# A change to a kernel

A Trainium2 kernel in raw Bass. Each change is traced through the code before it is run; then its result is given, and at the end why.

## The inputs

From the reference program:

~~~python
kernel_name = 'mk_macaron_d1_jaxref_r8_69cd41'
~~~

The reference program's inputs, by name, type and shape:

~~~text
L0_attn_hidden: float32 [8, 512, 128]
L0_attn_W_ctrl: float32 [128, 864]
L0_attn_b_ctrl: float32 [864]
L0_attn_W_block: float32 [64, 2, 2]
L0_attn_qconv_w: float32 [128, 4]
L0_attn_kconv_w: float32 [128, 4]
L0_attn_vconv_w: float32 [128, 4]
L0_attn_rms_m_w: float32 [8]
L0_attn_rms_v_w: float32 [128]
L0_attn_W_out: float32 [256, 128]
L0_attn_b_out: float32 [128]
L0_ffn_router_w: float32 [8, 128]
L0_ffn_gate_w: float32 [8, 512, 128]
L0_ffn_up_w: float32 [8, 512, 128]
L0_ffn_down_w: float32 [8, 128, 512]
~~~

## The kernel

This version passes the check below. Parts that the changes do not touch are left out, as marked.

~~~python
from contextlib import ExitStack
import numpy as np
import concourse.bass as bass
from concourse import mybir
P = 128
B, S, D = 8, 512, 128
H, HD, KT = 16, 8, 4
E, I = 8, 512
CH = I // P
NB = S // P
TILES = NB * B
TOP_K = 2
TOK = TILES * P
SLOT_TILES = TOK * TOP_K // P + E
R = 8
# ... lines 16 to 21 stand in the diff
    [0, D, D // 2, D, D, D, D, H, H, D]).tolist()
PAIR_ROWS = 5
HEAD_ROWS = 3 * HD + 2
FIRST = PAIR_ROWS * NPAIR + D
SECOND = HEAD_ROWS * H
QKV = 3 * D
CK = 4
NC = P // CK
SEG = 8
NG = P // SEG
L_BU = 0
L_BC = L_BU + 2
L_BANG = L_BC + 2
# ... lines 35 to 41 stand in the diff
L_IOTA = L_PAIR + 2
L_TOK = L_IOTA + P
L_TRI = L_TOK + TILES
L_TAPS = L_TRI + P
L_END = L_TAPS + P
# ... lines 47 to 59 left out
U32 = mybir.dt.uint32
I32 = mybir.dt.int32
AX = mybir.AxisListType
ds = bass.ds
RING_CREDIT = 2
ROWS_CREDIT = R
X_CREDIT, UP_CREDIT, SILU_CREDIT, H_CREDIT, TURN_CREDIT, HT_CREDIT, DOWN_CREDIT, EO_CREDIT = 1, 2, 2, 2, 2, 2, 2, 1
# ... lines 67 to 73 stand in the diff
RING_ROUTER2 = RING_ATT + NB * BLOCK_USES
def over(ap, axis, n):
    a = ap.unsqueeze(axis)
    shape = list(a.shape)
    shape[axis] = n
    return a.broadcast_to(shape)
class Chain:
    def __init__(self, eng, sem):
        self.eng, self.sem, self.base, self.k, self.saved = eng, sem, 0, 0, []
    def link(self, ins):
        ins.then_inc(self.sem, 1)
        self.k += 1
        self.eng.wait_ge(self.sem, self.base + self.k)
    def restart(self):
        self.eng.sem_clear(self.sem)
        self.base, self.k = 0, 0
    def mark(self, ins):
        ins.then_inc(self.sem, 1)
        self.k += 1
        return self.k
    def reached(self, k):
        self.eng.wait_ge(self.sem, k)
    def enter(self, i, per):
        self.saved.append((self.base, self.k))
        self.base, self.k = self.base + self.k + i * per, 0
    def leave(self, rounds, per):
        assert self.k == per, (self.k, per)
        self.base, k = self.saved.pop()
        self.k = k + rounds * per
def macaron_kernel(nc, hidden, w_first, w_second, taps, tap_rows_in, bias_second, lane_consts, w_mem, w_vec, router_wt, gate_wt, up_wt, down_wt, out):
    ctx = ExitStack()
    with ctx:
        def sb(name, shape):
            return ctx.enter_context(nc.sbuf_tensor(name, shape, F32))
        def sem(name):
            return ctx.enter_context(nc.semaphore(name))
        X = sb("X", [P, TILES, D])
        first_w = sb("first_w", [P, FIRST])
        second_w = sb("second_w", [P, KT, SECOND])
# ... lines 113 to 119 stand in the diff
        ident = lc[:, L_ID:L_ID + P]
        ones = sb("ones", [P, P])
        arena = sb("arena", [P, ARENA])
        class Space:
            def __init__(self, at):
                self.at = at
            def take(self, size):
                self.at += size
                assert self.at <= ARENA, self.at
                return arena[:, self.at - size:self.at]
        ffn = Space(0)
# ... lines 131 to 133 left out
        rows = ffn.take(R * D).rearrange("p (r d) -> p r d", d=D)
        xsT = ffn.take(2 * P).rearrange("p (k t) -> p k t", k=2)
        silu = ffn.take(2 * I).rearrange("p (k t) -> p k t", k=2)
# ... lines 137 to 143 stand in the diff
        region = att.take(B * C_OG)
        pair_rows = region[:, 0:PAIR_ROWS * B * NPAIR].rearrange("p (r b m) -> p r b m", b=B, m=NPAIR)
        head_rows = region[:, PAIR_ROWS * B * NPAIR:].rearrange("p (r b h) -> p r b h", b=B, h=H)
# ... lines 147 to 159 left out
        cos_a = pre.take(BB * P)
        sq = score[:, 0:B * D].rearrange("p (b d) -> p b d", d=D)
        qk_sq = score[:, 0:2 * HD * P].rearrange("p (s i t) -> p s i t", s=2, i=HD)
# ... lines 163 to 176 stand in the diff
        q_state = att.take(P * HD).rearrange("p (t i) -> p t i", i=HD)
        kk = att.take(3 * (P + 1) + 1)
        qk = att.take(CK * P).rearrange("p (d t) -> p d t", d=CK)
        delta = att.take(P * HD).rearrange("p (t j) -> p t j", j=HD)
        rot = att.take(4 * BB * P).rearrange("p (r c n t) -> p r c n t", r=2, c=2, n=BB)
        run = att.take(SEG * 6 * BB * NG).rearrange("p (l r c n) -> p l r c n", l=SEG, r=2, c=3)
# ... lines 183 to 188 stand in the diff
        decay4 = sb("decay4", [P, NC])
        beta = sb("beta", [P, P])
        norms = sb("norms", [P, 2, P])
        vec = sb("vec", [P, NG + 1, 2 * BB])
        vec_ss = sb("vec_ss", [P, B])
        rv = sb("rv", [P, B])
# ... lines 195 to 198 left out
        stats = sb("stats", [P, 4, B])
        tok_w = sb("tok_w", [P, TOP_K, TILES])
        place = sb("place", [P, 3, TOP_K, TILES])
# ... lines 202 to 208 stand in the diff
        gate_ps = ctx.enter_context(nc.psum_tensor("gate_ps", [P, 2, I], F32))
        up_ps = ctx.enter_context(nc.psum_tensor("up_ps", [P, 2, I], F32))
        xt_ps = ctx.enter_context(nc.psum_tensor("xt_ps", [P, 4 * P], F32))
        eo_ps = ctx.enter_context(nc.psum_tensor("eo_ps", [P, 4 * P], F32))
        turn = ctx.enter_context(nc.psum_tensor("turn", [P, 2, 4 * P], F32))
        x_in, c_in, w_in, e_in, x_out = sem("x_in"), sem("c_in"), sem("w_in"), sem("e_in"), sem("x_out")
        consts_ready = sem("consts_ready")
        dve_step, pool_step = sem("dve_step"), sem("pool_step")
        centered, squared, var_ready, std_ready, xn_ready = (
            sem(n) for n in ("centered", "squared", "var_ready", "std_ready", "xn_ready"))
        turned, turn_free = sem("turned"), sem("turn_free")
        xnT_ready = sem("xnT_ready")
        logits_ready, shifted, exps_ready, colsums_ready, tokw_ready = (
            sem(n) for n in ("logits_ready", "shifted", "exps_ready", "colsums_ready", "tokw_ready"))
        sums_seen = sem("sums_seen")
        masks_ready, prefix_ready, onehot_ready, onehot_used, token_of_ready, slots_ready = (
            sem(n) for n in ("masks_ready", "prefix_ready", "onehot_ready", "onehot_used", "token_of_ready",
                             "slots_ready"))
        x_turned, xsT_ready, gate_ready, up_ready, silu_ready, h_ready, h_turned, hT_ready, down_done, eo_ready = (
            sem(n) for n in ("x_turned", "xsT_ready", "gate_ready", "up_ready", "silu_ready", "h_ready", "h_turned",
                             "hT_ready", "down_done", "eo_ready"))
        xn_stored = sem("xn_stored")
        rows_in = [sem(f"rows_in{k}") for k in range(R)]
        eo_stored = [sem(f"eo_stored{k}") for k in range(STORES)]
        rows_added, group_done = sem("rows_added"), sem("group_done")
        att_free, ctrl_ready, og_biased, gate_sig = (
            sem(n) for n in ("att_free", "ctrl_ready", "og_biased", "gate_sig"))
        ang_reduced, sincos_ready, qk_squared, qk_ssq, qk_std, pre_done = (
            sem(n) for n in ("ang_reduced", "sincos_ready", "qk_squared", "qk_ssq", "qk_std", "pre_done"))
        halo_ready, pairs_used, vec_ready, vec_squared, chain_done = (
# ... lines 239 to 247 stand in the diff
        x_src = hidden.rearrange("b (n t) d -> t n b d", t=P)
        res = out.rearrange("b (n t) d -> t n b d", t=P)
        @block.sync
        def _(sp):
            def load_experts():
                sp.dma_start(gate_w, gate_wt).then_inc(e_in, 16)
                sp.dma_start(up_w, up_wt).then_inc(e_in, 16)
                sp.dma_start(down_w, down_wt).then_inc(e_in, 16)
            sp.dma_start(lc[:, :], lane_consts).then_inc(c_in, 16)
            sp.dma_start(rout_w[:, :], router_wt).then_inc(c_in, 16)
            for n in range(NB):
                sp.dma_start(X[:, n * B:(n + 1) * B, :], x_src[:, n]).then_inc(x_in, 16)
            load_experts()
            sp.dma_start(first_w[:, :], w_first).then_inc(w_in, 16)
            sp.dma_start(second_w[:, :, :], taps).then_inc(w_in, 16)
# ... lines 263 to 269 stand in the diff
                    sp.wait_ge(xn_ready, 2 * NB * phase + n + 1)
                    sp.dma_start(xn_dram[n * B * P:(n + 1) * B * P, :].rearrange("(b t) d -> t b d", t=P),
                                 xn[:, :, :]).then_inc(xn_stored, 16)
                with sp.Fori(0, GATHER_LOOPS) as i:
                    for k in range(R):
                        sp.wait_ge(eo_ready, phase * SLOT_TILES + i * R + k + 1 + EO_CREDIT)
# ... lines 276 to 278 left out
            sp.wait_ge(att_free, NB + 1)
            load_experts()
            experts(1)
            for g in range(ADD_LOOPS):
                sp.wait_ge(group_done, ADD_LOOPS + g + 1)
                n, b0 = g * ADD_TILES // B, g * ADD_TILES % B
                sp.dma_start(res[:, n, b0:b0 + ADD_TILES],
                             X[:, g * ADD_TILES:(g + 1) * ADD_TILES, :]).then_inc(x_out, 16)
            sp.wait_ge(x_out, 16 * ADD_LOOPS)
        @block.tensor
        def _(pe):
            def bank(u):
                return turn[:, u % 2, :]
            def ln_turns(u, layer):
                pe.wait_ge(xn_ready, layer + 1)
                for half in range(2):
                    pe.wait_ge(turn_free, u[0] + half + 1)
# ... lines 296 to 298 left out
                    last.then_inc(turned, 1)
            def router(u0, layer0, phase):
                with pe.Fori(0, NB) as n:
                    ln_turns((u0 + 4 * n, u0), layer0 + n)
                    pe.wait_ge(xnT_ready, 2 * (layer0 + n + 1))
                    for half in range(2):
                        pe.wait_ge(turn_free, u0 + 4 * n + 2 + half + 1)
# ... lines 306 to 308 left out
                        last.then_inc(turned, 1)
                u = u0 + 4 * NB
                pe.wait_ge(turn_free, u + 1)
                pe.wait_ge(masks_ready, phase + 1)
                masks = router_tmp[:, 5].rearrange("p m e -> p (m e)")
                pe.matmul(turn[:, u % 2, 0:TILES * E], lc[:, L_TRI:L_TRI + P], masks, start=True, stop=True)
                pe.matmul(turn[:, u % 2, TILES * E:2 * TILES * E], ones[:, :], masks,
                          start=True, stop=True).then_inc(turned, 1)
                u += 1
                pe.wait_ge(turn_free, u + 1)
                pe.wait_ge(colsums_ready, phase + 1)
                pe.matmul(turn[:, u % 2, 0:2 * E], ones[:, :], sums[:, 0, :],
# ... lines 321 to 338 stand in the diff
                pe.wait_ge(e_in, 48 * (phase + 1))
                pe.wait_ge(slots_ready, phase + 1)
                pe.wait_ge(turn_free, phase * (RING_ROUTER2 - RING_ROUTER1) + ROUTER_USES + RING_CREDIT)
                def turn_rows(i, k):
                    pe.wait_ge(rows_in[k % R], 16 * (phase * (GATHER_LOOPS + ADD_LOOPS) + i + k // R + 1))
                    pe.wait_ge(xsT_ready, j0 + i * R + k + X_CREDIT)
                    pe.transpose(xt_ps[:, 0:P], rows[:, k % R, :], ident).then_inc(x_turned, 1)
# ... lines 346 to 391 left out
            def stage(n, U):
                par = (RING_ATT + STAGE_USES) % 2
# ... lines 394 to 412 left out
                def lane_group(u, cols):
                    pe.wait_ge(turn_free, U + u + 1)
                    for k, col in enumerate(cols):
                        last = pe.transpose(turn[0:P, (par + u) % 2, k * P:(k + 1) * P], col, ident)
                    last.then_inc(turned, 1)
# ... lines 418 to 430 left out
            def project(n, U):
                par = RING_ATT % 2
                u = 0
                pe.wait_ge(vec_squared, n + 1)
                for half in range(2):
                    pe.wait_ge(turn_free, U + u + 1)
                    for k in range(2):
                        for c in range(2):
                            last = pe.matmul(turn[:, (par + u) % 2, 2 * k:2 * k + 2],
                                             vec_sq[:, c * BB + 2 * half + k, :],
# ... lines 441 to 462 stand in the diff
                    project(n, RING_ATT + 2 * STAGE_USES + n * BLOCK_USES)
                project(NB - 1, RING_ATT + STAGE_USES + (NB - 1) * BLOCK_USES)
            pe.wait_ge(c_in, 32)
# ... lines 466 to 472 left out
        def _(act):
            def ln_part(layer, n8):
                act.wait_ge(centered, layer + 1)
                act.activation(sq, xn[:, :, :], ACT.Square).then_inc(squared, 1)
                act.wait_ge(var_ready, layer + 1)
                act.activation(stats[:, 1, :], stats[:, 0, :], ACT.Sqrt, bias=eps_ln,
                               scale=1.0 / D).then_inc(std_ready, 1)
            def router(u0, layer0, phase):
                with act.Fori(0, NB) as n:
                    ln_part(layer0 + n, None)
                    for half in range(2):
                        act.wait_ge(turned, u0 + 4 * n + half + 1)
                        act.activation(xnT[:, 4 * half:4 * half + 4, KT - 1:],
                                       turn[:, (u0 + half) % 2, :].rearrange("p (b t) -> p b t", t=P),
                                       ACT.Copy).then_inc(xnT_ready, 1)
                        act.wait_ge(xnT_ready, 2 * (layer0 + n) + half + 1)
                        act.sem_inc(turn_free, 1)
                    for half in range(2):
                        act.wait_ge(turned, u0 + 4 * n + 2 + half + 1)
# ... lines 492 to 525 left out
            def src(par, u, k0, k1):
                return turn[:, (par + u) % 2, k0 * P:k1 * P]
            def stage(n, U, first=False):
                par = RING_ATT % 2
# ... lines 530 to 539 left out
                for b in range(B):
                    for half in range(2):
                        act.wait_ge(turned, U + 2 + 2 * b + half + 1)
                        ps = turn[:, (par + half) % 2, :]
# ... lines 544 to 576 left out
                for c in range(2):
                    act.wait_ge(turned, U + u + 1)
                    act.activation(upd[:, c * BB * P:(c + 1) * BB * P], src(par, u, 0, 4), ACT.Sigmoid,
                                   bias=lc[:, L_BU + c:L_BU + c + 1]).then_inc(turn_free, 1)
                    u += 1
                for c in range(2):
                    act.wait_ge(turned, U + u + 1)
                    act.activation(cand[:, c * BB * P:(c + 1) * BB * P], src(par, u, 0, 4), ACT.Silu,
                                   bias=lc[:, L_BC + c:L_BC + c + 1]).then_inc(turn_free, 1)
                    u += 1
            def prepare(n):
                act.wait_ge(att_free, n + 1)
                act.activation(qk_sq, qkv[:, 0:2], ACT.Square).then_inc(qk_squared, 1)
# ... lines 590 to 595 left out
                act.activation(norms[:, :, :], norms[:, :, :], ACT.Sqrt, bias=eps_norm).then_inc(qk_std, 1)
            def read_out(n, U):
                par = RING_ATT % 2
                u = 0
                act.wait_ge(vec_ready, n + 1)
                act.activation(vec_sq, vec_cut, ACT.Square, scale=VEC_DOWN).then_inc(vec_squared, 1)
                for half in range(2):
                    act.wait_ge(turned, U + u + 1)
                    act.activation(vec_ss[:, 4 * half:4 * half + 4], src(par, u, 0, 4)[:, 0:4], ACT.Copy)
                    act.activation(rv[:, 4 * half:4 * half + 4], src(par, u, 0, 4)[:, 0:4], ACT.Sqrt, bias=eps_vec,
                                   scale=1.0 / D).then_inc(vstd_ready, 1)
# ... lines 607 to 627 stand in the diff
                stage(0, RING_ATT, first=True)
                with act.Fori(0, NB - 1) as n:
                    prepare(n)
# ... lines 631 to 635 left out
            act.wait_ge(c_in, 32)
# ... lines 637 to 643 left out
        def _(dve):
            chain = Chain(dve, dve_step)
            link = chain.link
            def layernorm(layer, x_block, stored=None):
# ... lines 648 to 651 left out
                dve.tensor_tensor(xn[:, :, :], x_block, over(stats[:, 2, :], 2, D), ALU.subtract).then_inc(centered, 1)
                dve.wait_ge(squared, layer + 1)
                dve.tensor_reduce(stats[:, 0, :], sq, AX.X, ALU.add).then_inc(var_ready, 1)
# ... lines 655 to 657 left out
            def router(u0, layer0, phase):
# ... lines 659 to 665 left out
                lg, z, ex, m1, m2, both, z2, w, before, whole, pos, ping, tmp = (router_tmp[:, k] for k in range(13))
# ... lines 667 to 694 left out
                src, dst = whole, ping
                step = 1
                while step < TILES:
                    dve.tensor_copy(dst[:, 0:step, :], src[:, 0:step, :])
                    link(dve.tensor_tensor(dst[:, step:, :], src[:, step:, :], src[:, 0:TILES - step, :], ALU.add))
                    src, dst = dst, (tmp if dst is ping else ping)
                    step *= 2
                link(dve.tensor_tensor(pos, pos, src, ALU.add))
                dve.wait_ge(turn_free, u0 + 4 * NB + 2 + RING_CREDIT)
                cnt, tot = sums[:, 1, E:2 * E], sums[:, 1, 0:E]
                need, first, acc, _ = (base_tile[:, k, :] for k in range(4))
# ... lines 706 to 721 left out
                num, tile, row = (place[:, k] for k in range(3))
                link(dve.tensor_scalar(tile, num, P / 2 - 0.5, 1.0 / P, ALU.subtract, ALU.mult))
                link(dve.tensor_scalar(tile, tile, ROUND, None, ALU.add))
                link(dve.tensor_scalar(tile, tile, ROUND, None, ALU.subtract))
# ... lines 726 to 744 stand in the diff
                    dve.wait_ge(x_turned, j0 + i * R + k + 1 + ROWS_CREDIT)
                    dve.wait_ge(up_ready, j0 + i * R + k + 1)
                    dve.tensor_copy(xsT[:, k % 2, :], xt_ps[:, 0:P]).then_inc(xsT_ready, 1)
# ... lines 748 to 789 left out
            def by_step(a):
                if len(a.shape) == 2:
                    return a.rearrange("p (c r) -> p c r", r=CK)
                return a.rearrange("p (c r) x -> p c r x", r=CK)
            def before_recurrence(n):
# ... lines 795 to 823 left out
                kn_c, qn_c, kb_c, z_c, ke_c, qs_c = (by_step(a) for a in (kn, qn, kb, z, kb_end, q_state))
# ... lines 825 to 872 left out
                dve.sem_inc(pre_done, 1)
            def recurrence(n):
                z_c, ke_c, de_c = (by_step(a) for a in (z, kb_end, delta))
# ... lines 876 to 879 left out
                for c in range(NC):
# ... lines 881 to 889 left out
                    reached(k)
                    link(dve.tensor_tensor(
# ... lines 892 to 921 stand in the diff
                dve.sem_inc(att_free, 1)
            def attention():
                block_layernorm(0)
                with dve.Fori(0, NB - 1) as n:
                    chain.restart()
# ... lines 927 to 937 stand in the diff
            for e in range(E):
                dve.memset(order[:, e:e + 1], float(E - e))
            dve.memset(states[:, 0, :], 0.0)
            dve.memset(decay[:, :, :], 1.0)
# ... lines 942 to 948 stand in the diff
            dve.sem_inc(rows_added, ROWS_CREDIT)
            dve.sem_inc(xsT_ready, X_CREDIT)
            dve.sem_inc(up_ready, UP_CREDIT)
            dve.sem_inc(silu_ready, SILU_CREDIT)
            dve.sem_inc(h_ready, H_CREDIT)
            dve.sem_inc(h_turned, TURN_CREDIT)
# ... lines 955 to 976 stand in the diff
            router(RING_ROUTER2, 2 * NB, 1)
            experts(1)
        @block.gpsimd
        def _(pool):
            chain = Chain(pool, pool_step)
            link = chain.link
            link(pool.memset(vec[:, 0, :], 0.0))
            def gathers(phase):
                loops0 = phase * (GATHER_LOOPS + ADD_LOOPS)
                pool.wait_ge(token_of_ready, phase + 1)
# ... lines 987 to 1022 stand in the diff
                pool.nop(nofuse=True)
                n_t = BB * P
# ... lines 1025 to 1041 left out
                pool.sem_inc(pairs_used, 1)
# ... lines 1043 to 1076 left out
                pool.wait_ge(att_free, n + 1)
                pool.nop(nofuse=True)
                for k in range(2):
                    last = pool.tensor_scalar(
                        vec_cut[:, k * BB:(k + 1) * BB, :].rearrange("p n (g l) -> p (n g) l", l=SEG),
                        halves[0][:, k * n_t:(k + 1) * n_t].rearrange("p (l m) -> p m l", l=SEG),
                        VEC_CUT, -VEC_CUT, ALU.min, ALU.max)
# ... lines 1084 to 1105 stand in the diff
                read_terms(n)
            gathers(1)
def lane_constants(x):
    bc = x["L0_attn_b_ctrl"]
    lc = np.zeros((P, L_END), np.float32)
    lanes_bp = lambda a: np.tile(a, (2, 1))
    lc[:, L_BU:L_BC] = lanes_bp(bc[C_UG:C_ANG].reshape(NPAIR, 2))
    lc[:, L_BC:L_BANG] = lanes_bp(bc[C_CAND:C_Q].reshape(NPAIR, 2))
# ... lines 1114 to 1120 stand in the diff
    lc[:, L_PAIR:L_IOTA] = np.repeat(np.eye(2, dtype=np.float32), NPAIR, axis=0)
    lc[:, L_IOTA:L_TOK] = np.arange(P)
    lc[:, L_TOK:L_TRI] = np.arange(TOK).reshape(TILES, P).T
# ... lines 1124 to 1130 left out
                           by_head(C_Q), by_head(C_K), by_head(C_V), np.arange(C_A, C_OG)])
def kernel(**inputs):
    import concourse.bacc as bacc
# ... lines 1134 to 1148 stand in the diff
    arrays = {
        "hidden": x["L0_attn_hidden"],
        "w_first": w_ctrl[:, :FIRST],
        "w_second": w_ctrl[:, FIRST:],
        "taps": np.broadcast_to(taps, (P, KT, SECOND)),
# ... lines 1154 to 1160 stand in the diff
        "up_wt": x["L0_ffn_up_w"].transpose(2, 0, 1),
        "down_wt": x["L0_ffn_down_w"].reshape(E, D, CH, P).transpose(3, 0, 2, 1),
    }
# ... lines 1164 to 1170 left out
~~~

## The check

Each version is built for the chip and then run in the instruction-level simulator with its race detector on. The run must end, and the outputs must be finite and agree with the reference within bounds. A version can fail by a data race, a semaphore race, a deadlock, NaN or inf, wrong values, a read of memory that it has not written, or a refusal by the build. The simulator fills memory that was never written with NaN and refuses most reads of bytes that still belong to an earlier tile.

## Change 1, to the kernel above

~~~diff
--- before.py
+++ after.py
@@ -16,6 +16,7 @@
 GATHER_LOOPS = SLOT_TILES // R
 ADD_TILES = R // TOP_K
 ADD_LOOPS = TILES // ADD_TILES
+OH = 8
 NPAIR = D // 2
 BB = B // 2
 C_UG, C_ANG, C_CAND, C_Q, C_K, C_V, C_A, C_BE, C_OG, C_END = np.cumsum(
@@ -35,7 +36,7 @@
 L_WB = L_BANG + 1
 L_RMSV = L_WB + 4
 L_RMSM = L_RMSV + 2
-L_BOG = L_RMSM + HD
+L_BOG = L_RMSM + 1
 L_BOUT = L_BOG + D
 L_ID = L_BOUT + D
 L_PAIR = L_ID + P
@@ -67,7 +68,7 @@
 ARENA = 36000
 STORES = 4
 ROUTER_USES = 4 * NB + 3
-BLOCK_USES = 2 + 16 + 12 + 2 + 4
+BLOCK_USES = 2 + 16 + 12 + 10
 RING_ROUTER1 = 0
 RING_ATT = ROUTER_USES
 STAGE_USES = 2 + 16 + 12
@@ -113,7 +114,7 @@
         second_b = sb("second_b", [KT, SECOND])
         tap_rows = sb("tap_rows", [KT, SECOND])
         tap_in = sb("tap_in", [KT, P])
-        mem_w = sb("mem_w", [P, HD, 2 * D])
+        mem_w = sb("mem_w", [P, D])
         vec_w = sb("vec_w", [P, 2, 2 * D])
         rout_w = sb("rout_w", [P, E])
         lc = sb("lc", [P, L_END])
@@ -137,7 +138,7 @@
         hid = ffn.take(2 * I).rearrange("p (k t) -> p k t", k=2)
         hT = ffn.take(2 * I).rearrange("p (k t) -> p k t", k=2)
         eo = ffn.take(STORES * D).rearrange("p (k t) -> p k t", k=STORES)
-        onehot = ffn.take(4 * (P + SLOT_TILES)).rearrange("p (k t) -> p k t", k=4)
+        onehot = ffn.take(2 * OH * (P + SLOT_TILES)).rearrange("p (k m t) -> p k m t", k=2, m=OH)
         second_tmp = ffn.take(SECOND)
         router_tmp = ffn.take(13 * TILES * E).rearrange("p (k m e) -> p k m e", k=13, e=E)
         att = Space(0)
@@ -163,14 +164,14 @@
         during = Space(att.at)
         pred = during.take(2 * CK * HD * (HD + 1)).rearrange("p (k t j i) -> p k t j i", k=2, t=CK, j=HD)
         outer = during.take(HD * HD * (CK + 1)).rearrange("p (x s) -> p x s", s=CK + 1)
-        post = Space(att.at)
-        terms = post.take(2 * NC * HD * 3 * CK).rearrange("p (k c j x) -> p k c j x", k=2, j=HD, x=3 * CK)
+        post = Space(max(att.at + B * D, during.at))
+        terms = post.take(4 * (NC // 2) * HD * 3 * CK).rearrange("p (k c j x) -> p k c j x", k=4, j=HD, x=3 * CK)
         reads = post.take(HD * P).rearrange("p (t j) -> p t j", j=HD)
-        reads_sq = post.take(HD * P).rearrange("p (t j) -> p t j", j=HD)
         late = Space(att.at)
-        memT = late.take(HD * P).rearrange("p (j t) -> p j t", j=HD)
+        mem_tok = late.take(B * D)
+        mem_sq = late.take(B * D)
+        memT = late.take(B * P).rearrange("p (b t) -> p b t", t=P)
         ym = late.take(B * D).rearrange("p (b d) -> p b d", d=D)
-        yv = late.take(B * D).rearrange("p (b d) -> p b d", d=D)
         att.at = max(pre.at, post.at, late.at)
         z = att.take(P * 2 * HD).rearrange("p (t x) -> p t x", x=2 * HD)
         kb_end = att.take(P * HD).rearrange("p (t i) -> p t i", i=HD)
@@ -183,6 +184,7 @@
         vprod = att.take(4 * BB * P)
         vec_cut = att.take(2 * BB * P).rearrange("p (c t) -> p c t", t=P)
         vec_sq = vprod[:, 0:2 * BB * P].rearrange("p (c t) -> p c t", t=P)
+        yv = vprod[:, 2 * BB * P:].rearrange("p (b d) -> p b d", d=D)
         part = vprod[:, 0:2 * BB * P].rearrange("p (k n) -> p k n", k=2)
         states = sb("states", [P, NC + 1, HD * HD])
         decay = sb("decay", [P, 3, P + 1])
@@ -202,7 +204,7 @@
         base_tile = sb("base_tile", [P, 4, E])
         slot_of = ctx.enter_context(nc.sbuf_tensor("slot_of", [P, TOP_K, TILES], U32))
         token_of = ctx.enter_context(nc.sbuf_tensor("token_of", [P, SLOT_TILES], U32))
-        ids_now = ctx.enter_context(nc.sbuf_tensor("ids_now", [P, R], U32))
+        ids_now = ctx.enter_context(nc.sbuf_tensor("ids_now", [P, 2, R // 2], U32))
         expert_f = sb("expert_f", [P, SLOT_TILES])
         expert_of = ctx.enter_context(nc.sbuf_tensor("expert_of", [P, SLOT_TILES], I32))
         sums = sb("sums", [P, 4, 2 * E])
@@ -239,9 +241,11 @@
             sem(n) for n in ("halo_ready", "pairs_used", "vec_ready", "vec_squared", "chain_done"))
         terms_ready, terms_used = sem("terms_ready"), sem("terms_used")
         lanes_in, ang_in = sem("lanes_in"), sem("ang_in")
-        reads_ready, reads_squared, reads_ssq, reads_std, mem_ready = (
-            sem(n) for n in ("reads_ready", "reads_squared", "reads_ssq", "reads_std", "mem_ready"))
-        vstd_ready, rv_ready, y_ready = sem("vstd_ready"), sem("rv_ready"), sem("y_ready")
+        reads_ready, mem_in, reads_squared, reads_ssq, reads_std, mem_ready, memT_ready = (
+            sem(n) for n in ("reads_ready", "mem_in", "reads_squared", "reads_ssq", "reads_std", "mem_ready",
+                             "memT_ready"))
+        vstd_ready, rv_ready, yv_ready, weights_ready = (
+            sem(n) for n in ("vstd_ready", "rv_ready", "yv_ready", "weights_ready"))
         block = ctx.enter_context(nc.Block())
         xn_dram = nc.dram_tensor("xn_dram", [TOK, D], F32).ap()
         eo_dram = nc.dram_tensor("eo_dram", [SLOT_TILES * P, D], F32).ap()
@@ -263,7 +267,7 @@
             sp.dma_start(second_tmp, w_second).then_inc(w_in, 16)
             sp.dma_start(tap_rows[:, :], tap_rows_in).then_inc(w_in, 16)
             sp.dma_start(second_b[:, :], bias_second).then_inc(w_in, 16)
-            sp.dma_start(mem_w[:, :, :], w_mem).then_inc(w_in, 16)
+            sp.dma_start(mem_w[:, :], w_mem).then_inc(w_in, 16)
             sp.dma_start(vec_w[:, :, :], w_vec).then_inc(w_in, 16)
             def experts(phase):
                 for n in range(NB):
@@ -321,18 +325,15 @@
                           start=True, stop=True).then_inc(turned, 1)
                 u += 1
                 pe.wait_ge(turn_free, u + 1)
-                def tokens(i, start=False, stop=False):
-                    for k in range(4):
-                        pe.wait_ge(onehot_ready, phase * TOP_K * TILES + i * 4 + k + 1)
-                        pe.matmul(turn[:, u % 2, 0:SLOT_TILES], onehot[:, k, 0:P], onehot[:, k, P:],
-                                  start=start and k == 0, stop=stop and k == 3,
-                                  skip_group_check=True).then_inc(onehot_used, 1)
-                loops = TOP_K * TILES // 4
-                tokens(0, start=True)
-                with pe.Fori(1, loops - 1) as i:
-                    tokens(i)
-                tokens(loops - 1, stop=True)
-                pe.wait_ge(onehot_used, (phase + 1) * TOP_K * TILES + 4)
+                groups = TOP_K * TILES // OH
+                for i in range(groups):
+                    pe.wait_ge(onehot_ready, phase * groups + i + 1)
+                    for k in range(OH):
+                        last = pe.matmul(turn[:, u % 2, 0:SLOT_TILES], onehot[:, i % 2, k, 0:P],
+                                         onehot[:, i % 2, k, P:], start=i + k == 0,
+                                         stop=i == groups - 1 and k == OH - 1)
+                    last.then_inc(onehot_used, 1)
+                pe.wait_ge(onehot_used, (phase + 1) * groups + 2)
                 pe.sem_inc(turned, 1)
             def experts(phase):
                 j0 = phase * SLOT_TILES
@@ -441,22 +442,43 @@
                                              lc[:, L_PAIR:L_PAIR + 2], start=(c == 0), stop=(c == 1))
                     last.then_inc(turned, 1)
                     u += 1
+                for half in range(2):
+                    pe.wait_ge(turn_free, U + u + 1)
+                    for k in range(2):
+                        for c in range(2):
+                            last = pe.matmul(turn[:, (par + u) % 2, 2 * k * D:2 * (k + 1) * D],
+                                             vec_cut[:, c * BB + 2 * half + k, :],
+                                             vec_w[:, c, :], start=(c == 0), stop=(c == 1))
+                    last.then_inc(turned, 1)
+                    u += 1
+                pe.wait_ge(reads_ready, n + 1)
+                for half in range(2):
+                    pe.wait_ge(turn_free, U + u + 1)
+                    for k in range(4):
+                        last = pe.transpose(turn[:, (par + u) % 2, k * P:(k + 1) * P],
+                                            reads[:, :, 4 * half + k], ident)
+                    last.then_inc(turned, 1)
+                    u += 1
                 pe.wait_ge(mem_ready, n + 1)
-                for bp in range(BB):
+                for half in range(2):
                     pe.wait_ge(turn_free, U + u + 1)
-                    bk = (par + u) % 2
-                    for j in range(HD):
-                        pe.matmul(turn[:, bk, 0:2 * D], memT[32 * bp:32 * bp + 32, j, :],
-                                  mem_w[32 * bp:32 * bp + 32, j, :], start=(j == 0), stop=(j == HD - 1),
-                                  tile_position=(32 * bp, 0))
-                    for c in range(2):
-                        last = pe.matmul(turn[:, bk, 2 * D:4 * D], vec_cut[:, c * BB + bp, :],
-                                         vec_w[:, c, :], start=(c == 0), stop=(c == 1))
+                    for k in range(4):
+                        b = 4 * half + k
+                        last = pe.transpose(turn[:, (par + u) % 2, k * P:(k + 1) * P],
+                                            mem_tok[:, b * D:(b + 1) * D], ident)
+                    last.then_inc(turned, 1)
+                    u += 1
+                for half in range(2):
+                    pe.wait_ge(memT_ready, 2 * n + half + 1)
+                    pe.wait_ge(turn_free, U + u + 1)
+                    for k in range(4):
+                        last = pe.matmul(turn[:, (par + u) % 2, k * D:(k + 1) * D], memT[:, 4 * half + k, :],
+                                         mem_w[:, :], start=True, stop=True)
                     last.then_inc(turned, 1)
                     u += 1
                 assert u == BLOCK_USES - STAGE_USES
             def attention():
-                pe.wait_ge(att_free, 1)
+                pe.wait_ge(weights_ready, 1)
                 stage(0, RING_ATT)
                 with pe.Fori(0, NB - 1) as n:
                     stage(n + 1, RING_ATT + STAGE_USES + n * BLOCK_USES)
@@ -607,21 +629,35 @@
                     act.wait_ge(vstd_ready, 2 * n + half + 1)
                     act.sem_inc(turn_free, 1)
                     u += 1
-                act.wait_ge(reads_ready, n + 1)
-                act.activation(reads_sq, reads, ACT.Square).then_inc(reads_squared, 1)
+                act.wait_ge(rv_ready, n + 1)
+                for half in range(2):
+                    act.wait_ge(turned, U + u + 1)
+                    for k in range(4):
+                        b = 4 * half + k
+                        last = act.activation(yv[:, b, :], src(par, u, k, k + 1), ACT.Copy, scale=rv[:, b:b + 1])
+                    last.then_inc(yv_ready, 1)
+                    act.wait_ge(yv_ready, 2 * n + half + 1)
+                    act.sem_inc(turn_free, 1)
+                    u += 1
+                by_j = lambda a: a.rearrange("p (m j) -> p j m", j=HD)
+                for half in range(2):
+                    act.wait_ge(turned, U + u + 1)
+                    ps = src(par, u, 0, 4).rearrange("p (j m) -> p j m", j=4)
+                    act.activation(by_j(mem_sq)[:, 4 * half:4 * half + 4, :], ps, ACT.Square).then_inc(
+                        reads_squared, 1)
+                    act.activation(by_j(mem_tok)[:, 4 * half:4 * half + 4, :], ps, ACT.Copy).then_inc(mem_in, 1)
+                    act.wait_ge(mem_in, 2 * n + half + 1)
+                    act.sem_inc(turn_free, 1)
+                    u += 1
                 act.wait_ge(reads_ssq, n + 1)
                 act.activation(norms[:, 0, :], norms[:, 0, :], ACT.Sqrt, bias=eps_rms,
                                scale=1.0 / HD).then_inc(reads_std, 1)
-                act.wait_ge(rv_ready, n + 1)
-                for bp in range(BB):
+                for half in range(2):
                     act.wait_ge(turned, U + u + 1)
-                    act.activation(ym[:, 2 * bp:2 * bp + 2, :],
-                                   src(par, u, 0, 2).rearrange("p (b d) -> p b d", d=D), ACT.Copy)
-                    for b2 in range(2):
-                        last = act.activation(yv[:, 2 * bp + b2, :], src(par, u, 2 + b2, 3 + b2), ACT.Copy,
-                                              scale=rv[:, 2 * bp + b2:2 * bp + b2 + 1])
-                    last.then_inc(y_ready, 1)
-                    act.wait_ge(y_ready, BB * n + bp + 1)
+                    act.activation(memT[:, 4 * half:4 * half + 4, :],
+                                   src(par, u, 0, 4).rearrange("p (b t) -> p b t", t=P),
+                                   ACT.Copy).then_inc(memT_ready, 1)
+                    act.wait_ge(memT_ready, 2 * n + half + 1)
                     act.sem_inc(turn_free, 1)
                     u += 1
             def attention():
@@ -726,19 +762,21 @@
                 link(dve.scalar_tensor_tensor(row, tile, -float(P), num, ALU.mult, ALU.add))
                 dve.tensor_copy(slot_of[:, :, :], num)
                 tiles = lc[:, L_IOTA:L_IOTA + SLOT_TILES]
+                for i in range(TOP_K * TILES // OH):
+                    c, m = i * OH // TILES, i * OH % TILES
+                    dve.wait_ge(onehot_used, phase * TOP_K * TILES // OH + i + 1)
+                    dve.tensor_tensor(onehot[:, i % 2, :, 0:P], over(lc[:, L_IOTA:L_IOTA + P], 1, OH),
+                                      over(row[:, c, m:m + OH], 2, P), ALU.is_equal)
+                    in_tile = onehot[:, i % 2, :, P:]
+                    link(dve.tensor_tensor(in_tile, over(tiles, 1, OH), over(tile[:, c, m:m + OH], 2, SLOT_TILES),
+                                           ALU.is_equal))
+                    dve.tensor_tensor(in_tile, in_tile, over(lc[:, L_TOK + m:L_TOK + m + OH], 2, SLOT_TILES),
+                                      ALU.mult).then_inc(onehot_ready, 1)
                 link(dve.tensor_scalar(expert_f[:, :], tiles, first[:, 1:2], None, ALU.is_ge))
                 for e in range(2, E):
                     link(dve.scalar_tensor_tensor(expert_f[:, :], tiles, first[:, e:e + 1], expert_f[:, :],
                                                   ALU.is_ge, ALU.add))
                 dve.tensor_copy(expert_of[:, :], expert_f[:, :]).then_inc(slots_ready, 1)
-                with dve.Fori(0, TILES // 2) as i:
-                    for k in range(4):
-                        m, c = i * 2 + k // TOP_K, k % TOP_K
-                        dve.wait_ge(onehot_used, phase * TOP_K * TILES + i * 4 + k + 1)
-                        dve.tensor_scalar(onehot[:, k, 0:P], lc[:, L_IOTA:L_IOTA + P], row[:, c, ds(m, 1)], None,
-                                          ALU.is_equal)
-                        dve.tensor_scalar(onehot[:, k, P:], tiles, tile[:, c, ds(m, 1)],
-                                          lc[:, ds(m + L_TOK, 1)], ALU.is_equal, ALU.mult).then_inc(onehot_ready, 1)
             def experts(phase):
                 j0 = phase * SLOT_TILES
                 def copy_rows(i, k):
@@ -892,30 +930,39 @@
                         outer[:, :, 0:CK].rearrange("p (j i) s -> p s j i", i=HD),
                         over(ke_c[:, c], 2, HD), over(de_c[:, c], 3, HD), ALU.mult))
                     link(dve.tensor_reduce(states[:, c + 1, :], outer[:, :, :], AX.X, ALU.add))
-                dve.sem_inc(chain_done, 1)
-            def after_recurrence(n):
-                re_c = by_step(reads)
-                for r in range(CK):
-                    dve.wait_ge(terms_ready, CK * n + r + 1)
-                    dve.tensor_reduce(re_c[:, :, r, :], terms[:, r % 2, :, :, 0:HD + r + 1], AX.X,
-                                      ALU.add).then_inc(terms_used, 1)
-                dve.wait_ge(terms_used, CK * (n + 1) + 2)
-                link(dve.tensor_copy(states[:, 0, :], states[:, NC, :]))
-                dve.sem_inc(reads_ready, 1)
-                dve.wait_ge(reads_squared, n + 1)
-                dve.tensor_reduce(norms[:, 0, :], reads_sq, AX.X, ALU.add).then_inc(reads_ssq, 1)
-                dve.wait_ge(reads_std, n + 1)
-                link(dve.reciprocal(norms[:, 0, :], norms[:, 0, :]))
-                dve.tensor_tensor(memT.rearrange("p j t -> p t j"), reads, over(norms[:, 0, :], 2, HD),
-                                  ALU.mult).then_inc(mem_ready, 1)
+                    if c % (NC // 2) == NC // 2 - 1:
+                        dve.sem_inc(chain_done, 1)
+            def after_recurrence(n, U):
                 dve.wait_ge(vstd_ready, 2 * (n + 1))
                 link(dve.reciprocal(rv[:, :], rv[:, :]))
                 link(dve.tensor_scalar(vec_ss[:, :], vec_ss[:, :], VEC_OVER, VEC_DOWN, ALU.is_lt, ALU.mult))
                 dve.tensor_tensor(rv[:, :], rv[:, :], vec_ss[:, :], ALU.mult).then_inc(rv_ready, 1)
-                dve.wait_ge(y_ready, BB * (n + 1))
-                link(dve.tensor_tensor(ym, ym, yv, ALU.add))
-                link(dve.tensor_tensor(ym, ym, over(lc[:, L_BOUT:L_BOUT + D], 1, B), ALU.add))
+                re_c = by_step(reads)
+                for k in range(2 * CK):
+                    half, r = k // CK, k % CK
+                    dve.wait_ge(terms_ready, 2 * CK * n + k + 1)
+                    dve.tensor_reduce(re_c[:, half * NC // 2:(half + 1) * NC // 2, r, :],
+                                      terms[:, k % 4, :, :, 0:HD + r + 1], AX.X, ALU.add).then_inc(terms_used, 1)
+                dve.wait_ge(terms_used, 2 * CK * (n + 1) + 4)
+                dve.sem_inc(reads_ready, 1)
+                link(dve.tensor_copy(states[:, 0, :], states[:, NC, :]))
+                dve.wait_ge(yv_ready, 2 * (n + 1))
+                link(dve.tensor_tensor(yv, yv, over(lc[:, L_BOUT:L_BOUT + D], 1, B), ALU.add))
+                dve.wait_ge(reads_squared, 2 * (n + 1))
+                dve.tensor_reduce(norms[:, 0, :], mem_sq.rearrange("p (m j) -> p m j", j=HD), AX.X,
+                                  ALU.add).then_inc(reads_ssq, 1)
+                dve.wait_ge(reads_std, n + 1)
+                link(dve.reciprocal(norms[:, 0, :], norms[:, 0, :]))
+                dve.wait_ge(mem_in, 2 * (n + 1))
+                mem3 = mem_tok.rearrange("p (m j) -> p m j", j=HD)
+                dve.tensor_tensor(mem3, mem3, over(norms[:, 0, :], 2, HD), ALU.mult).then_inc(mem_ready, 1)
                 dve.wait_ge(gate_sig, n + 1)
+                for half in range(2):
+                    dve.wait_ge(turned, U + 8 + half + 1)
+                    bs = slice(4 * half, 4 * half + 4)
+                    dve.tensor_tensor(ym[:, bs], turn[:, (RING_ATT + half) % 2, :].rearrange("p (b d) -> p b d", d=D),
+                                      yv[:, bs], ALU.add).then_inc(turn_free, 1)
+                dve.wait_ge(turn_free, U + 10 + RING_CREDIT)
                 link(dve.tensor_tensor(ym, ym, gate, ALU.mult))
                 xb = X[:, ds(n * B, B), :]
                 link(dve.tensor_tensor(xb, xb, ym, ALU.add))
@@ -927,11 +974,11 @@
                     before_recurrence(n)
                     block_layernorm(n + 1)
                     recurrence(n)
-                    after_recurrence(n)
+                    after_recurrence(n, RING_ATT + 2 * STAGE_USES + n * BLOCK_USES)
                 chain.restart()
                 before_recurrence(NB - 1)
                 recurrence(NB - 1)
-                after_recurrence(NB - 1)
+                after_recurrence(NB - 1, RING_ATT + STAGE_USES + (NB - 1) * BLOCK_USES)
             dve.memset(ones[:, :], 1.0)
             for k, v in enumerate((LN_EPS, RMS_EPS, NORM_EPS, RMS_EPS * VEC_DOWN ** 2)):
                 dve.memset(epsv[:, k:k + 1], v)
@@ -942,7 +989,7 @@
             dve.memset(xnT[:, :, 0:KT - 1], 0.0)
             link(dve.memset(sums[:, :, :], 0.0))
             dve.sem_inc(halo_ready, 1)
-            dve.sem_inc(terms_used, 2)
+            dve.sem_inc(terms_used, 4)
             dve.sem_inc(consts_ready, 1)
             dve.sem_inc(turn_free, RING_CREDIT)
             dve.sem_inc(x_turned, ROWS_CREDIT)
@@ -955,22 +1002,12 @@
             dve.sem_inc(hT_ready, HT_CREDIT)
             dve.sem_inc(down_done, DOWN_CREDIT)
             dve.sem_inc(eo_ready, EO_CREDIT)
-            dve.sem_inc(onehot_used, 4)
+            dve.sem_inc(onehot_used, 2)
             dve.sem_inc(xn_stored, 16)
             for k in range(STORES):
                 dve.sem_inc(eo_stored[k], 16)
             dve.wait_ge(x_in, 16 * NB)
             router(RING_ROUTER1, 0, 0)
-            dve.wait_ge(w_in, 16 * 7)
-            dve.tensor_tensor(second_w[:, :, :], second_w[:, :, :], over(second_tmp, 1, KT), ALU.mult)
-            dve.tensor_tensor(second_b[:, :], second_b[:, :], tap_rows[:, :], ALU.mult)
-            dve.tensor_copy(tap_in[:, :], lc[0:KT, L_TAPS:L_END])
-            for j in range(HD):
-                dve.tensor_scalar(mem_w[:, j, :], mem_w[:, j, :], lc[:, L_RMSM + j:L_RMSM + j + 1], None, ALU.mult)
-            for c in range(2):
-                last = dve.tensor_scalar(vec_w[:, c, :], vec_w[:, c, :], lc[:, L_RMSV + c:L_RMSV + c + 1], None,
-                                         ALU.mult)
-            link(last)
             dve.sem_inc(att_free, 1)
             experts(0)
             attention()
@@ -987,36 +1024,39 @@
                 pool.wait_ge(xn_stored, 16 * (NB * (phase + 1) + 1))
                 if phase:
                     pool.wait_ge(rows_added, R * ADD_LOOPS * phase + ROWS_CREDIT)
-                def all_rows_in(i, first):
-                    for k in range(R):
-                        pool.wait_ge(rows_in[k], 16 * (loops0 + first + i))
-                        pool.nop(nofuse=True)
-                def fetch(i, first, table, src, free, free0):
-                    link(pool.tensor_copy(*table))
+                def fetch(i, half, first, table, src, free, free0, before=True):
+                    ks = range(half * R // 2, (half + 1) * R // 2)
+                    if before:
+                        for k in ks:
+                            pool.wait_ge(rows_in[k], 16 * (loops0 + first + i))
+                            pool.nop(nofuse=True)
+                    link(pool.tensor_copy(ids_now[:, half, :], table))
                     pool.nop(nofuse=True)
-                    for k in range(R):
+                    for k in ks:
                         pool.wait_ge(free, free0 + i * R + k + 1)
                         pool.nop(nofuse=True)
                         pool.indirect_dma_start(
                             out=rows[:, k, :], out_offset=None, in_=src,
-                            in_offset=bass.IndirectOffsetOnAxis(ap=ids_now[:, k:k + 1], axis=0),
+                            in_offset=bass.IndirectOffsetOnAxis(ap=ids_now[:, half, k % (R // 2):k % (R // 2) + 1],
+                                                                axis=0),
                         ).then_inc(rows_in[k], 16)
-                fetch(0, 0, (ids_now[:, :], token_of[:, 0:R]), xn_dram, x_turned, phase * SLOT_TILES)
+                for half in range(2):
+                    fetch(0, half, 0, token_of[:, half * R // 2:(half + 1) * R // 2], xn_dram, x_turned,
+                          phase * SLOT_TILES, before=False)
                 with pool.Fori(1, GATHER_LOOPS) as i:
-                    chain.enter(i - 1, 1)
-                    all_rows_in(i, 0)
-                    fetch(i, 0, (ids_now[:, :], token_of[:, ds(i * R, R)]), xn_dram, x_turned, phase * SLOT_TILES)
-                chain.leave(GATHER_LOOPS - 1, 1)
+                    chain.enter(i - 1, 2)
+                    for half in range(2):
+                        fetch(i, half, 0, token_of[:, ds(i * R + half * (R // 2), R // 2)], xn_dram, x_turned,
+                              phase * SLOT_TILES)
+                chain.leave(GATHER_LOOPS - 1, 2)
                 for k in range(STORES):
                     pool.wait_ge(eo_stored[k], 16 * (SLOT_TILES // STORES * (phase + 1) + 1))
                 with pool.Fori(0, ADD_LOOPS) as i:
-                    chain.enter(i, 1)
-                    all_rows_in(i, GATHER_LOOPS)
-                    fetch(i, GATHER_LOOPS,
-                          (ids_now[:, :].rearrange("p (c t) -> p c t", c=TOP_K),
-                           slot_of[:, :, ds(i * ADD_TILES, ADD_TILES)]),
-                          eo_dram, rows_added, phase * R * ADD_LOOPS)
-                chain.leave(ADD_LOOPS, 1)
+                    chain.enter(i, TOP_K)
+                    for c in range(TOP_K):
+                        fetch(i, c, GATHER_LOOPS, slot_of[:, c, ds(i * ADD_TILES, ADD_TILES)], eo_dram, rows_added,
+                              phase * R * ADD_LOOPS)
+                chain.leave(ADD_LOOPS, TOP_K)
             def rotation(n):
                 chain.restart()
                 pool.wait_ge(sincos_ready, n + 1)
@@ -1084,22 +1124,35 @@
                 last.then_inc(vec_ready, 1)
                 link(pool.tensor_copy(vec[:, 0, :], vec[:, NG, :]))
             def read_terms(n):
-                pool.wait_ge(chain_done, n + 1)
-                pool.nop(nofuse=True)
-                before = states[:, 0:NC, :].rearrange("p c (j i) -> p c j i", i=HD)
                 de_c = delta.rearrange("p (c r) j -> p c r j", r=CK)
                 qk_c = qk.rearrange("p d (c r) -> p d c r", r=CK)
                 qs_c = q_state.rearrange("p (c r) i -> p c r i", r=CK)
-                for r in range(CK):
-                    pool.wait_ge(terms_used, CK * n + r + 1)
+                for k in range(2 * CK):
+                    half, r = k // CK, k % CK
+                    cs = slice(half * NC // 2, (half + 1) * NC // 2)
+                    before = states[:, cs, :].rearrange("p c (j i) -> p c j i", i=HD)
+                    if r == 0:
+                        pool.wait_ge(chain_done, 2 * n + half + 1)
+                        pool.nop(nofuse=True)
+                    pool.wait_ge(terms_used, 2 * CK * n + k + 1)
                     pool.nop(nofuse=True)
-                    last = pool.tensor_tensor(terms[:, r % 2, :, :, 0:HD], before, over(qs_c[:, :, r, :], 2, HD),
+                    last = pool.tensor_tensor(terms[:, k % 4, :, :, 0:HD], before, over(qs_c[:, cs, r, :], 2, HD),
                                               ALU.mult)
                     for d in range(r + 1):
-                        last = pool.tensor_tensor(terms[:, r % 2, :, :, HD + d], de_c[:, :, r - d, :],
-                                                  over(qk_c[:, d, :, r], 2, HD), ALU.mult)
+                        last = pool.tensor_tensor(terms[:, k % 4, :, :, HD + d], de_c[:, cs, r - d, :],
+                                                  over(qk_c[:, d, cs, r], 2, HD), ALU.mult)
                     last.then_inc(terms_ready, 1)
             n_s = BB * NG
+            pool.wait_ge(c_in, 32)
+            pool.wait_ge(w_in, 16 * 7)
+            pool.tensor_tensor(second_w[:, :, :], second_w[:, :, :], over(second_tmp, 1, KT), ALU.mult)
+            pool.tensor_tensor(second_b[:, :], second_b[:, :], tap_rows[:, :], ALU.mult)
+            pool.tensor_copy(tap_in[:, :], lc[0:KT, L_TAPS:L_END])
+            pool.tensor_scalar(mem_w[:, :], mem_w[:, :], lc[:, L_RMSM:L_RMSM + 1], None, ALU.mult)
+            for c in range(2):
+                last = pool.tensor_scalar(vec_w[:, c, :], vec_w[:, c, :], lc[:, L_RMSV + c:L_RMSV + c + 1], None,
+                                          ALU.mult)
+            last.then_inc(weights_ready, 1)
             gathers(0)
             with pool.Fori(0, NB) as n:
                 rotation(n)
@@ -1114,7 +1167,7 @@
     lc[:, L_BANG:L_WB] = lanes_bp(bc[C_ANG:C_CAND].reshape(NPAIR, 1))
     lc[:, L_WB:L_RMSV] = lanes_bp(x["L0_attn_W_block"].reshape(NPAIR, 4))
     lc[:, L_RMSV:L_RMSM] = lanes_bp(x["L0_attn_rms_v_w"].reshape(NPAIR, 2))
-    lc[:, L_RMSM:L_BOG] = x["L0_attn_rms_m_w"]
+    lc[:, L_RMSM] = np.tile(x["L0_attn_rms_m_w"], H)
     lc[:, L_BOG:L_BOUT] = bc[C_OG:C_END]
     lc[:, L_BOUT:L_ID] = x["L0_attn_b_out"]
     lc[:, L_ID:L_PAIR] = np.eye(P, dtype=np.float32)
@@ -1134,15 +1187,11 @@
     from concourse.bass_utils import run_bass_kernel_spmd
     x = {k: np.asarray(v) for k, v in inputs.items()}
     w_out = x["L0_attn_W_out"]
-    mem = w_out[:D].reshape(H, HD, D)
     w_ctrl = x["L0_attn_W_ctrl"][:, control_columns()]
     taps = np.zeros((KT, SECOND), np.float32)
     for s3, k in enumerate("qkv"):
         taps[:, s3 * D:(s3 + 1) * D] = x[f"L0_attn_{k}conv_w"].reshape(H, HD, KT).transpose(2, 1, 0).reshape(KT, D)
     taps[KT - 1, QKV:] = 1.0
-    w_mem = np.zeros((B, H, HD, 2, D), np.float32)
-    for b in range(B):
-        w_mem[b, :, :, b % 2] = mem
     w_vec = np.zeros((2, NPAIR, 2, 2, D), np.float32)
     for b in range(2):
         w_vec[b, :, :, b] = w_out[D:].reshape(NPAIR, 2, D)
@@ -1154,7 +1203,7 @@
         "tap_rows_in": taps,
         "bias_second": np.broadcast_to(x["L0_attn_b_ctrl"][control_columns()[FIRST:]], (KT, SECOND)),
         "lane_consts": lane_constants(x),
-        "w_mem": w_mem.reshape(P, HD, 2 * D),
+        "w_mem": w_out[:D],
         "w_vec": w_vec.reshape(P, 2, 2 * D),
         "router_wt": x["L0_ffn_router_w"].T,
         "gate_wt": x["L0_ffn_gate_w"].transpose(2, 0, 1),
~~~

### Trace

1. Hunks in order.
 - OH=8 is added, L_RMSM shrinks to one column, and BLOCK_USES goes from 36 to 40.
 - `mem_w` becomes [P, D]; `onehot` becomes two slots of eight; `terms` gets four slots of 16 chunks and moves.
 - `mem_tok`, `mem_sq`, `memT` and `ym` are laid in `late`; `yv` moves into `vprod`.
 - `ids_now` is split in halves, and semaphores `mem_in`, `memT_ready`, `yv_ready` and `weights_ready` appear.
 - The PE token loop is regrouped, and `project` is rebuilt with ten ring uses. ACT `read_out` and the DVE one-hot and `after_recurrence` follow.
 - Weight preparation moves from DVE to Pool, gathers fetch by halves, `read_terms` runs by halves, and host layouts change.

2. Layout. TILES=32 and SLOT_TILES=72. In ffn, `onehot` grows from 800 to 3200 words. The printed takes, with the three expert weights at 4096 words each, come to about 24,100 of 36,000. `mem_w` shrinks by 1920 words. Space closes.

3. One-hot. There are 64/8 = 8 groups. DVE waits `onehot_used` at 1, 2, 3, ... against a credit of 2. Group 2 reuses slot 0 and needs 3, which is PE's group 0. The last group waits for 8. PE ends at 8+2=10, and phase 1 starts by waiting for 9, its first unused slot. Operands are all [P, 8, 128] or [P, 8, 72]. The write and in-place multiply of `in_tile` are separated by `link`. `start=i + k == 0` is true once only, and `stop` once. Phase 1's count continues from 10, so this closes.

4. Weights on Pool. Seven loads stand on `w_in`, and the wait is `16 * 7`; `c_in` is waited to 32. PE now waits `weights_ready`, raised by the last Pool operation, and all its operands are SBUF. Can attention overwrite `second_tmp` while Pool reads it? Pool reaches `gathers(0)` only afterwards, and experts(0) needs those gathers before DVE enters attention. `lc[:, L_RMSM] = np.tile(..., H)` gives 128 values in the row order of `w_out[:D]`.

5. Gathers. `fetch` writes `ids_now[:, half, :]` after waiting for the four `rows_in` of that half from the previous round. Two links per trip match `enter(i - 1, 2)` and `leave(..., 2)`. The first two fetches stand outside the loop. Row k takes column `k % 4` of half `k // 4`, the same order as before.

6. Early terms. `chain_done` rises after c=15 and c=31, each after a linked reduction into `states`. Half 0 reads states 0 to 15, all finished. Does `terms` hit `pred` or `outer`? Those take 576+320=896 words, and `post` begins at offset 1024. Term slots: k=0..3 use the credit of 4, k=4 waits for 5, and k=7 waits for 8. DVE copies `states[:, NC]` into slot 0 only after `terms_used` reaches 8(n+1)+4. `mem_sq` at 1024..2048 overlaps `terms`, but ACT writes it only after PE transposed `reads`, which follows `reads_ready` and that wait. `reads` at 7168 is clear of `ym`, ending at 4096.

7. Values. Each transposed `reads[:, :, j]` gives lanes b·16+h as columns; `by_j` puts them at lane·8+j, so block b of `mem_tok` holds h·8+j. That matches `mem_w` rows. `norms` is then [token, lane], 128 wide. `yv` sits in the upper half of `vprod`, and `vec_sq` in the lower. The next rotation waits `sincos_ready`, whose producing lines are left out, so nothing is claimed there.

8. Ring over a block. Ten uses: 0–7 are freed by ACT, 8–9 by DVE. U−RING_ATT is even, so the bank of use u is (par+u)%2. With credit 2, use u waits `turn_free >= U+u+1`. Can DVE's final wait U+12 be met by the next stage? Its `ln_turns` needs `xn_ready`, which DVE raises later, so that wait is sound.

9. Hand-over from ACT to DVE inside the block. Use 8 waits `memT_ready` 2n+1 and `turn_free` U+9, i.e. uses 0–6 freed plus credit. PE then finishes use 8 and raises `turned` to U+9. DVE waits exactly `turned, U + 8 + half + 1` with half=0, and its add does `.then_inc(turn_free, 1)`. Meanwhile ACT handles use 7: the activation raises `memT_ready` to 2n+2, then `act.wait_ge(memT_ready, ...)`, then `act.sem_inc(turn_free, 1)`.
 Is DVE's increment ordered after ACT's? Use 8 depended only on the first half of `memT`, so no.
 For use 9 PE waits `memT_ready` 2n+2, then `turn_free >= U+10`. From U+9, one increment suffices: ACT's release of use 7 or DVE's release of use 8. Either may come first.

10. Does another wait order the pair? DVE's last waits before the half loop are `mem_in`, `reads_std` and `gate_sig`, all before use 7's release or unrelated to it. `memT_ready` 2n+2 shows that bank 7 has been read, so PE does not overwrite live data, but it fires before ACT's `sem_inc`. The semaphore's count at that wait is therefore ambiguous although the bank itself is safe. In the old project every release came from ACT in order, so this mixture is new.

11. Deadlock. ACT waits `rv_ready` before use 2; DVE supplies it after the recurrence, which needs no ring use. Pool's terms need DVE's `terms_used`, and DVE consumes them in the same k order. `mem_ready` follows `reads_std`, which ACT raises before `memT`. No cycle appears.

12. Weighing. Spaces, shapes, counts and values close on the printed lines. The remaining fault is the wait `turn_free >= U+10`, which unordered increments from ACT and DVE can each satisfy. It recurs in every block and does not touch data, so the forecast is a report of a semaphore race. The doubt is whether the detector counts a wait whose data is protected by `memT_ready`.

Verdict before the run: it fails with a semaphore race (chance of passing: 35 in 100).

### Result

The version failed with a semaphore race.

~~~text
SemaphoreRace: DVE (I-5323) increments semaphore 114:turn_free from 89 to 90 and is not ordered after PE (I-1978)'s wait for it >= 89, which can be met by Activation (I-3971) (incremented it to 89) and also by this update: on hardware the wait may pass after either.
~~~

## Trying a fix

Step 9 found this fault. In block 0, U is 79: PE's wait for 89 is use 9's U+10, Activation's update to 89 releases use 7, and DVE's 89 to 90 releases use 8. DVE's release must follow Activation's; a `turn_free` wait before DVE's adds supplies that order.

~~~diff
--- before.py
+++ after.py
@@ -958,4 +958,5 @@
                 dve.tensor_tensor(mem3, mem3, over(norms[:, 0, :], 2, HD), ALU.mult).then_inc(mem_ready, 1)
                 dve.wait_ge(gate_sig, n + 1)
+                dve.wait_ge(turn_free, U + 8 + RING_CREDIT)
                 for half in range(2):
                     dve.wait_ge(turned, U + 8 + half + 1)
~~~

With uses 0 to 7 released and a credit of 2, the new wait asks for U+10, which only Activation's release of use 7 can complete. Both DVE releases then follow it. Activation needs nothing from DVE after `mem_ready`, so no cycle arises, and DVE's wait for U+12 already closes the hand-over back. No count or space changes. The remaining risk is a second fault in left-out lines, such as an overlap of `yv` in `vprod`. Chance of passing: 84 in 100.

The patched version passed the check.

The run confirms that DVE's added wait for U+10 orders both its releases after Activation's release of use 7; the patched version was not run on a chip. The patch cures the fault and keeps the whole change. It gives up the overlap of DVE's first add with that release. A DVE release ordered after PE's wait would also be safe.

## Why change 1 failed

The rule comes from the message and from how a wait for at least a count works: an increment that the wait did not count is safe when ordered after the wait, or after the increments that it counted. DVE's release had neither order. The kernel before the change released every ring use of `read_out` from ACT, in program order.

On a chip no data looks harmed (not run). Use 9 overwrites the bank of use 7, whose read is proved done by `memT_ready` 2n + 2, raised by ACT's activation. The Trainium skill's PSUM page says such an engine-attached update fires on completion. Likely only the checker objects.

The trace in hindsight. Steps 9 and 10 decided it. Recounted and agreeing: the ffn total 24,096 words, `onehot_used` ending at 10, `terms` clear of `pred` and `outer`, `reads` at 7168. The doubt whether the detector counts a wait whose data `memT_ready` protects is settled: it does. Step 7 left the `vprod` overlap with `sincos_ready` open on left-out lines; the patched version keeps that layout, so the check does not object there.

To carry over. When a change moves the release of some ring slots from one engine to another, list which increments can bring the shared counter to each producer's threshold; a separate data semaphore that guards the bank does not by itself order the counter's increments.
